# A change to a kernel

A Trainium2 kernel in raw Bass. Each change is traced through the code before it is run; then its result is given, and at the end why.

## The inputs

From the reference program:

~~~python
kernel_name = 'mk_macaron_d1_jaxref_r4_fe6fb5'
~~~

The reference program's inputs, by name, type and shape:

~~~text
L0_attn_u: float32 [2, 1024, 512]
L0_attn_W_in: float32 [2320, 512]
L0_attn_conv_w: float32 [1280, 1, 4]
L0_attn_conv_b: float32 [1280]
L0_attn_dt_bias: float32 [16]
L0_attn_A_log: float32 [16]
L0_attn_D: float32 [16]
L0_attn_norm_w: float32 [1024]
L0_attn_W_out: float32 [512, 1024]
L0_ffn_W_router: float32 [512, 8]
L0_ffn_We_gate: float32 [8, 512, 352]
L0_ffn_We_up: float32 [8, 512, 352]
L0_ffn_We_down: float32 [8, 352, 512]
L0_ffn_Ws_gate: float32 [512, 704]
L0_ffn_Ws_up: float32 [512, 704]
L0_ffn_Ws_down: float32 [704, 512]
~~~

## The kernel

This version passes the check below. Parts that the changes do not touch are left out, as marked.

~~~python
import concourse.bass as bass
from concourse import mybir
P = 128
D = 512
KD = D // P
TOK = 2048
NT = TOK // P
NB = 4
TB = NT // NB
BATCH = 2
BPB = NB // BATCH
TPB = NT // BATCH
NE = 8
FE = 352
NS = 2
# ... lines 16 to 21 left out
SJ = NS * NB // 2
# ... lines 23 to 29 left out
TILES = [(2 * BIG + t // 3, 1) if t % 3 == 2 else (2 * (t - t // 3), 2) for t in range(NTL)]
STEPS = [(j, a) for j, (_, count) in enumerate(TILES) for a in range(count)]
assert len(STEPS) == SLOTS and sorted(s + a for s, c in TILES for a in range(c)) == list(range(SLOTS))
# ... lines 33 to 43 left out
NF = len(FCH)
HEADS = 16
HD = 64
DI = HEADS * HD
KI = DI // P
NCH = 10
TAPS = 4
# ... lines 51 to 61 stand in the diff
class Chain:
    def __init__(self, eng, sem):
        self.eng, self.sem, self.count, self.turn = eng, sem, 0, 0
    def mark(self, ins):
        ins.then_inc(self.sem, 1)
        self.count += 1
    def join(self):
        self.eng.wait_ge(self.sem, self.turn + self.count)
    def step(self, ins):
        self.mark(ins)
        self.join()
    def enter(self, i, per_turn):
        self.turn, self.start, self.per_turn = i * per_turn, self.count, per_turn
    def leave(self, turns):
        assert self.count - self.start == self.per_turn, self.count - self.start
        self.count += (turns - 1) * self.per_turn
        self.turn = 0
# ... lines 79 to 84 stand in the diff
    def sb(name, shape, dt=F):
        return nc.alloc_sbuf_tensor(name, shape, dt)
    def sem(name):
        return nc.alloc_semaphore(name)
    def each(ap, n):
        return ap.rearrange("p (a o) -> p a o", o=1).broadcast_to([P, ap.shape[1], n])
    def some(ap, n):
        return ap.rearrange("p (o a) -> p o a", o=1).broadcast_to([P, n, ap.shape[1]])
    X = sb("X", [P, NT, D])
    ident = sb("ident", [P, P])
# ... lines 95 to 113 left out
    r_sum = sb("r_sum", [P, NT, NE], B16)
# ... lines 115 to 122 left out
    stri_b = sb("stri_b", [P, P], B16)
    cw = sb("cw", [P, NCH, TAPS + 1])
    hp = sb("hp", [P, 3 * HEADS])
    nw = sb("nw", [P, KI])
    negA = sb("negA", [P, HEADS])
    tri = sb("tri", [P, P])
# ... lines 129 to 135 stand in the diff
        def place(name, shape, dt=F):
            size = {F: 4, R: 4, U32: 4, B16: 2, F16: 2}[dt]
            for n in shape[1:]:
# ... lines 139 to 147 left out
    d_lo[0] = ff("d_lo0", [P, NF, D], R)
# ... lines 149 to 153 left out
    d_hi = ff("d_hi", [P, 2, NF, D], R)
    for m in range(1, RING):
        d_lo[m] = ff(f"d_lo{m}", [P, NF, D], R)
# ... lines 157 to 160 left out
    gate = ff("gate", [P, 2, D])
    hT = ff("hT", [P, 2, NF, D], R)
    xn = ff("xn", [P, NT, D])
    xs0 = ff("xs0", [P, 2, KD, D], R)
    xs1 = ff("xs1", [P, 2, KD, D], R)
    xs = [xs0, xs1]
    xn_at, xs0_at, xs1_at = (t[:].tensor.manual_sbuf_range[0] for t in (xn, xs0, xs1))
# ... lines 168 to 177 left out
    assert r_out[:].tensor.manual_sbuf_range[1] <= r_idx[:].tensor.manual_sbuf_range[0]
    assert r_in[:].tensor.manual_sbuf_range[1] <= r_cmp[:].tensor.manual_sbuf_range[0]
    oh_lo = nc.alloc_sbuf_tensor_at("oh_lo", [P, OHB, OHN, P], F16, offset=r_a[:].tensor.manual_sbuf_range[0])
    oh_hi = nc.alloc_sbuf_tensor_at("oh_hi", [P, OHB, OHN, SLOTS], F16, offset=oh_lo[:].tensor.manual_sbuf_range[1])
    assert oh_hi[:].tensor.manual_sbuf_range[1] <= 229376
    XG = 6
    xg = nc.alloc_sbuf_tensor_at("xg", [P, XG, D], F, offset=xn_at)
    yg = nc.alloc_sbuf_tensor_at("yg", [P, 2, TOPK, D], F, offset=xn_at + 8 * D * 2)
    ys = nc.alloc_sbuf_tensor_at("ys", [P, 2, 2, D], F, offset=xs0_at)
    xgT = nc.alloc_sbuf_tensor_at("xgT", [P, 2, 2, KD, P], R, offset=xs0_at + 8 * D * 2)
    mx = placer(arena)
    NQ = TB * HEADS
    zs = mx("zs", [P, TB, DI])
    wo = mx("wo", [P, 2, KI, D], R)
    xc = mx("xc", [P, NCH, D])
    y = mx("y", [P, 2, DI])
    L = mx("L", [P, HEADS, P])
    GB = mx("GB", [P, 2 * P])
    Bt = GB[:, P:2 * P]
    xdt = mx("xdt", [P, DI])
    xw = mx("xw", [P, DI])
    xD = mx("xD", [P, DI])
    dtT = xD[0:HEADS, 0:D]
    ysq = mx("ysq", [P, DI], B16)
    d_x = mx("d_x", [P, NQ])
    d_e = mx("d_e", [P, NQ])
    d_z = mx("d_z", [P, NQ])
    d_q = mx("d_q", [P, NQ])
    d_p = mx("d_p", [P, NQ])
    dts = mx("dts", [P, NQ])
    d_a = mx("d_a", [P, NQ])
    ncs = mx("ncs", [P, NQ])
    w_raw = mx("w_raw", [P, 2, KD, WU])
    S = mx("S", [P, 2, DI])
    acc = mx("acc", [P, 2, D])
    xn_m = acc
    yT = mx("yT", [P, 2, KI, P], R)
    wdt_raw = mx("wdt_raw", [P, KD, HEADS])
    wdt = mx("wdt", [P, 2, KD, HEADS], R)
    halo = mx("halo", [P, NCH, TAPS - 1])
    ssq = mx("ssq", [P, 2])
    rs = mx("rs", [P, 2])
    aparts = mx("aparts", [P, 3, NQ], B16)
# ... lines 221 to 226 stand in the diff
    pre = mx_x("pre", [P, 2, TAPS - 1 + D])
    place_of = lambda t: t[:].tensor.manual_sbuf_range
# ... lines 229 to 235 stand in the diff
    s_x = [sem(f"s_x{b}") for b in range(NB)]
    s_const = sem("s_const")
    c_pool = sem("c_pool")
    c_dve = sem("c_dve")
# ... lines 240 to 244 left out
    s_bf = sem("s_bf")
# ... lines 246 to 307 left out
    m_raw = [sem(f"m_raw{q}") for q in range(2)]
    m_whi = sem("m_whi")
    m_wlo = sem("m_wlo")
    m_cp = sem("m_cp")
    m_pre = sem("m_pre")
# ... lines 313 to 317 left out
    m_dx = sem("m_dx")
    m_de = sem("m_de")
    m_ap = sem("m_ap")
    m_cs = sem("m_cs")
    m_ncs = sem("m_ncs")
# ... lines 323 to 329 stand in the diff
    m_Bt = sem("m_Bt")
    m_xdt = sem("m_xdt")
    m_xD = sem("m_xD")
    m_xw = sem("m_xw")
    m_C = sem("m_C")
    m_yc = sem("m_yc")
    m_yd = sem("m_yd")
    m_M = sem("m_M")
    m_D = sem("m_D")
    m_Sd = sem("m_Sd")
    m_S = sem("m_S")
    m_E = sem("m_E")
    m_yi = sem("m_yi")
    m_yg = sem("m_yg")
    m_sq = sem("m_sq")
    m_rs = sem("m_rs")
    m_F = sem("m_F")
    m_yhi = sem("m_yhi")
    m_ylo = sem("m_ylo")
    m_out = sem("m_out")
    m_res = sem("m_res")
# ... lines 351 to 361 left out
    def wait_residual(eng, k):
# ... lines 363 to 366 left out
        elif k:
            eng.wait_ge(m_res, nm * NT)
    def loop_waits(eng, i):
        def after(s, n, each_turn, unit=1):
            if n <= 0:
                return
            eng.wait_ge(s, (i * each_turn + n) * unit)
        def settle(*sems):
            for s, each_turn in sems:
                eng.wait_ge(s, i * each_turn + each_turn)
        return after, settle
    block = nc.Block()
    with block:
        @block.sync
        def _(sp):
            def load_x(b):
                sp.dma_start(X[:, b * TB:(b + 1) * TB, :], x[:, b * TB:(b + 1) * TB, :]).then_inc(s_x[b], 16)
            load_x(0)
            for dst, src in ((wr, w_router), (cw, conv), (hp, heads), (nw, norm_w)):
                sp.dma_start(dst[:], src).then_inc(s_const, 16)
            def ffn(k):
                nf, nm = phase_counts(k)
                def load_piece(piece, e, s):
                    ds = bass.ds(e, 1)
                    to, arrived = raw_at[piece][s % RING][:], f_raw[piece][s % RING]
                    if piece == 0:
                        sp.dma_start(to, w_gate[ds].rearrange("o p c n -> p (o c) n")).then_inc(arrived, 16)
                    elif piece == 1:
                        sp.dma_start(to, w_up[ds].rearrange("o p c n -> p (o c) n")).then_inc(arrived, 16)
# ... lines 396 to 400 left out
                def used(piece, s):
                    if s < NS:
                        if piece < 2:
                            sp.wait_ge(f_gu, (nf * JOBS + (s + 1) * SJ // NS) * NF)
                        else:
                            sp.wait_ge(f_dn, (nf * 2 * SJ + (s + 1) * SJ // NS) * TB)
                    else:
                        sp.wait_ge((e_g, e_u, t_dn)[piece], nf * SLOTS + LAST[s - NS] + 1)
                def load(piece, s):
# ... lines 410 to 415 left out
                    else:
                        first, count = TILES[s - NS]
                        at = first + count - 1
                        load_piece(piece, sp.value_load(slot_e[0:1, at:at + 1], min_val=0, max_val=NE - 1), s)
                for piece in range(3):
                    if k and piece < 2:
                        sp.wait_ge(m_yg, nm * NT - 2 + piece)
                    elif k:
                        wait_residual(sp, k)
# ... lines 425 to 432 left out
                for b in range(NB):
                    sp.wait_ge(n_xn, nf * NT + (b + 1) * TB)
                    sp.dma_start(token_x[b * TB * P:(b + 1) * TB * P, :].rearrange("(a p) n -> p a n", p=P),
                                 xn[:, b * TB:(b + 1) * TB]).then_inc(d_xn, 16)
                sp.wait_ge(n_slot, 2 * (nf + 1))
# ... lines 438 to 440 left out
            def mixer(k):
                nf, _ = phase_counts(k)
                sp.wait_ge(t_dn, nf * SLOTS)
                sp.wait_ge(t_tp, nf * SLOTS)
                sp.wait_ge(b_tp, nf * 2 * TB)
                sp.dma_start(zs[:], w_out.rearrange("a p k n -> p a (k n)")).then_inc(m_wo_raw, 16)
# ... lines 447 to 461 stand in the diff
            shared, routed = nf * 2 * SJ * TB, nf * TOPK * NT
            def store(first, tiles):
                sp.dma_start(out[:, first:first + tiles, :], X[:, first:first + tiles, :]).then_inc(s_out, 16)
            sp.wait_ge(f_acc, shared - SJ * TB)
            for b in range(2):
                sp.wait_ge(g_add, routed - TOPK * (NT - (b + 1) * TB))
                store(b * TB, TB)
            sp.wait_ge(g_add, routed)
            sp.wait_ge(f_acc, shared - TB)
            store((2 + SECOND[2]) * TB, TB)
            for a in range(TB):
                sp.wait_ge(f_acc, shared - TB + a + 1)
                store((2 + SECOND[3]) * TB + a, 1)
            sp.wait_ge(s_out, (3 + TB) * 16)
        @block.gpsimd
        def _(pool):
            own = Chain(pool, c_pool)
            slot_rows = lambda c: bass.IndirectOffsetOnAxis(ap=slots[:, c:c + 1], axis=0)
# ... lines 480 to 489 left out
            own.mark(pool.memset(ident[:], 0.0))
            own.mark(pool.memset(tri[:], 1.0))
# ... lines 492 to 501 left out
            def ffn(k):
# ... lines 503 to 510 left out
                for b in range(NB):
                    if b or not nm:
                        pool.wait_ge(n_var, nf * NB + b + 1 - nm)
# ... lines 514 to 526 left out
                pool.wait_ge(d_xn, (nf + 1) * NB * 16)
# ... lines 528 to 546 left out
            def mixer(k):
# ... lines 548 to 552 left out
                pool.tensor_tensor(w_hl[:, 0, 1], w_raw[:, 0], w_hl[:, 0, 0].bitcast(F), ALU.subtract).then_inc(m_wlo, 1)
                for piece in range(2):
                    pool.wait_ge(m_wo_hi, piece + 1)
                    pool.tensor_tensor(wo[:, 1, 2 * piece:2 * piece + 2], zs[:, piece].rearrange("p (k n) -> p k n", k=2),
                                       wo[:, 0, 2 * piece:2 * piece + 2].bitcast(F), ALU.subtract).then_inc(m_wo_lo0, 1)
                pool.wait_ge(g_add, nf * TOPK * NT)
                def turn(i):
                    after, settle = loop_waits(pool, i)
                    pool.tensor_tensor(S[:, 0], zero[:].broadcast_to([P, DI]), zero[:].broadcast_to([P, DI]), ALU.add)\
                        .then_inc(m_zero, 1)
                    def unit_lo(w):
                        after(m_whi, w + 1, BPB * NWU)
                        pool.tensor_tensor(w_hl[:, w % 2, 1], w_raw[:, w % 2], w_hl[:, w % 2, 0].bitcast(F),
                                           ALU.subtract).then_inc(m_wlo, 1)
                    def rms(n):
# ... lines 568 to 571 left out
                        pool.tensor_tensor(rs[:, it], rs[:, it], mhalf[:, 0:1], ALU.pow).then_inc(m_rs, 1)
                    for j in range(BPB):
# ... lines 574 to 578 left out
                        for q in range(TB):
# ... lines 580 to 592 left out
                            pool.tensor_tensor(xw[:].rearrange("p (h d) -> p h d", d=HD),
                                               xdt[:].rearrange("p (h d) -> p h d", d=HD),
                                               each(wd[:, hq], HD), ALU.mult).then_inc(m_xw, 1)
# ... lines 596 to 599 left out
                            pool.tensor_tensor(y[:, n % 2], y[:, n % 2], xD[:], ALU.add).then_inc(m_yd, 1)
                            after(m_yi, n + 1, TPB)
                            after(m_z, 8 * (j + 1), 8 * BPB)
                            pool.tensor_tensor(y[:, n % 2], y[:, n % 2], zs[:, q], ALU.mult).then_inc(m_yg, 1)
# ... lines 604 to 612 left out
        def _(act):
# ... lines 614 to 616 left out
            def split_hi(dst, src, signal):
                act.activation(dst, src, ACT.Copy).then_inc(signal, 1)
            def norm_w_out(chunks):
                act.wait_ge(m_wo_raw, 16)
                for c in chunks:
                    w = zs[:, c // 2, c % 2 * D:(c % 2 + 1) * D]
                    act.activation(w, w, ACT.Copy, scale=nw[:, c:c + 1]).then_inc(m_wo_n, 1)
# ... lines 624 to 626 left out
            def ffn(k):
# ... lines 628 to 639 left out
                def x_copy(t):
# ... lines 641 to 644 left out
                    act.activation(tmpT[t % 2][:], bank[5 + t % 3][:], ACT.Copy).then_inc(n_cp, 1)
# ... lines 646 to 672 left out
                def result(n):
                    j, a = STEPS[n]
                    first, count = TILES[j]
# ... lines 676 to 679 left out
                    act.activation(ys[:, q, a], bank[Y + n % 2][:], ACT.Copy).then_inc(t_y, 1)
# ... lines 681 to 689 left out
                for job in range(SJ):
# ... lines 691 to 702 left out
                    if job == 0:
                        act.wait_ge(n_sh, nf + 1)
                        act.activation(r_b[:], r_a[:], ACT.Exp).then_inc(n_ex, 1)
# ... lines 706 to 740 left out
            def mixer(k):
# ... lines 742 to 744 left out
                act.wait_ge(m_raw[0], 16)
# ... lines 746 to 748 left out
                def turn(i):
                    after, settle = loop_waits(act, i)
# ... lines 751 to 759 left out
                    def conv_in(n, c):
# ... lines 761 to 765 left out
                        act.activation(acc[:, c % 2], b[:], ACT.Identity, bias=cw[:, c, TAPS:TAPS + 1],
                                       scale=cw[:, c, TAPS - 1:TAPS]).then_inc(m_pre, 1)
# ... lines 768 to 770 left out
                    def y_hi(n):
                        for half in range(2):
                            after(m_F, 2 * n + half + 1, 2 * TPB)
                            after(m_out, n, TPB)
                            split_hi(yT[:, 0, 4 * half:4 * half + 4],
                                     bank[6 + half][:].rearrange("p (c t) -> p c t", c=4), m_yhi)
                    def squares(n):
                        after(m_yg, n + 1, TPB)
                        after(m_rs, n - 1, TPB)
                        after(m_sq, n, TPB)
                        act.activation(ysq[:], y[:, n % 2], ACT.Square, accum_out=ssq[:, n % 2:n % 2 + 1]).then_inc(m_sq, 1)
                    for j in range(BPB):
                        for u in range(NWU):
                            w = j * NWU + u
                            unit_hi(w + 1)
                            if u < 5:
                                for c in (2 * u, 2 * u + 1):
                                    n = j * NCH + c
                                    conv_in(n, c)
                                    if c == 1:
                                        after(m_D, j * TB, TPB)
# ... lines 792 to 796 left out
                                if u == 1:
                                    after(m_dtT, j + 1, BPB)
                                    after(m_yd, j * TB, TPB)
                                    act.activation(dtT, bank[3][0:HEADS, :], ACT.Copy).then_inc(m_dtc, 1)
# ... lines 801 to 818 stand in the diff
                        act.activation(ecs[:], cs, ACT.Exp)
                        act.activation(dec[:], tot, ACT.Exp)
                        act.activation(wd[:], d_p[:], ACT.Exp).then_inc(m_dec, 1)
# ... lines 822 to 838 stand in the diff
                                squares(n - 1)
                            act.wait_ge(l_tp, i * TPB + (n + TB + 1))
                            split_hi(xb[:, 0, :, q * P:(q + 1) * P], bank[3][:].rearrange("p (c t) -> p c t", c=KD), l_hi)
# ... lines 842 to 848 stand in the diff
                with act.Fori(0, BATCH) as i:
                    turn(i)
            for k, what in enumerate(PLAN):
                (ffn if what == "ffn" else mixer)(k)
        @block.vector
        def _(dve):
            own = Chain(dve, c_dve)
# ... lines 856 to 865 left out
            def ln_scale(dst, xt, s):
                return dve.tensor_scalar(dst, xt, mv[:, s, 0:1], rstd[:, s:s + 1], ALU.subtract, ALU.mult)
            def lo_half(hl_lo, value, hl_hi, signal):
                dve.tensor_tensor(hl_lo, value, hl_hi.bitcast(F), ALU.subtract).then_inc(signal, 1)
            def ffn(k):
# ... lines 871 to 878 left out
                def block_scale(b):
                    if b or not nm:
                        dve.wait_ge(n_rstd, nf * NB + b + 1 - nm)
# ... lines 882 to 890 left out
                def shift_logits():
# ... lines 892 to 894 left out
                    dve.tensor_tensor(r_a[:], logits, each(r_1[:], NE), ALU.subtract).then_inc(n_sh, 1)
                def choose():
# ... lines 897 to 912 left out
                    dve.tensor_tensor(r_sum[:], r_msk[:, 0:NT], r_msk[:, NT:2 * NT], ALU.add).then_inc(n_msk, 1)
# ... lines 914 to 971 left out
                def one_hots(group):
                    buf = group % OHB
                    if group >= OHB:
                        dve.wait_ge(n_place_g, nf * (GROUPS - 1) + group - OHB + 1)
# ... lines 976 to 1009 left out
                def add_routed(t):
                    dve.wait_ge(g_y[t % 2], (nf * NT // 2 + t // 2 + 1) * TOPK * 16)
                    for slot in range(TOPK):
                        residual_written()
                        dve.scalar_tensor_tensor(X[:, t, :], yg[:, t % 2, slot], r_val[:, slot, t:t + 1], X[:, t, :],
                                                 ALU.mult, ALU.add).then_inc(g_add, 1)
# ... lines 1016 to 1091 left out
                for job in range(SJ):
                    v = (SJ + job) * NF + 1
                    to_mixer = job == SJ - 1 and PLAN[k + 1:k + 2] == ("mixer",)
                    for c in range(NF):
# ... lines 1096 to 1108 left out
                        first = (job * NF + c - 2) * 2
# ... lines 1110 to 1116 left out
            def mixer(k):
                nf, nm = phase_counts(k)
                wait_residual(dve, k)
                def turn(i):
                    after, settle = loop_waits(dve, i)
# ... lines 1122 to 1129 left out
                    def residual(n):
# ... lines 1131 to 1133 left out
                        dve.scalar_tensor_tensor(xt, bank[2][:], rs[:, n % 2:n % 2 + 1], xt,
                                                 ALU.mult, ALU.add).then_inc(m_res, 1)
                    for j in range(BPB):
# ... lines 1137 to 1150 left out
                        def softplus():
                            three = lambda t: t[:].rearrange("p (q h) -> p q h", h=HEADS)
                            after(m_dtp, j + 1, BPB)
                            own.step(dve.tensor_tensor(three(d_x), bank[2][:, 0:NQ].rearrange("p (q h) -> p q h", h=HEADS),
                                                       some(hp[:, 0:HEADS], TB), ALU.add))
                            own.step(dve.tensor_scalar(d_q[:], d_x[:], -1.0, None, ALU.mult))
                            dve.tensor_tensor(d_z[:], d_x[:], d_q[:], ALU.min).then_inc(m_dx, 1)
                        def log1p():
                            three = lambda t: t[:].rearrange("p (q h) -> p q h", h=HEADS)
                            after(m_de, j + 1, BPB)
                            own.step(dve.tensor_scalar(d_q[:], d_e[:], 2.0, None, ALU.add))
                            own.step(dve.reciprocal(d_p[:], d_q[:]))
                            own.step(dve.tensor_tensor(d_z[:], d_e[:], d_p[:], ALU.mult))
                            own.step(dve.tensor_tensor(d_q[:], d_z[:], d_z[:], ALU.mult))
                            own.step(dve.tensor_scalar(d_p[:], d_q[:], LOG1P[-1], None, ALU.mult))
                            for c in reversed(LOG1P[:-1]):
                                own.step(dve.scalar_tensor_tensor(d_p[:], d_p[:], c, d_q[:], ALU.add, ALU.mult))
                            own.step(dve.scalar_tensor_tensor(d_p[:], d_p[:], 1.0, d_z[:], ALU.add, ALU.mult))
                            own.step(dve.tensor_scalar(d_x[:], d_x[:], 0.0, None, ALU.max))
                            own.step(dve.scalar_tensor_tensor(dts[:], d_p[:], 2.0, d_x[:], ALU.mult, ALU.add))
                            own.step(dve.tensor_tensor(three(d_a), three(dts), some(negA[:], TB), ALU.mult))
                            own.step(dve.tensor_scalar(d_a[:], d_a[:], -1.0, DECAY_FLOOR, ALU.mult, ALU.max))
                            own.step(dve.tensor_copy(aparts[:, 0], d_a[:]))
                            own.step(dve.tensor_tensor(d_q[:], d_a[:], aparts[:, 0], ALU.subtract))
                            own.step(dve.tensor_copy(aparts[:, 1], d_q[:]))
                            own.step(dve.tensor_tensor(d_a[:], d_q[:], aparts[:, 1], ALU.subtract))
                            dve.tensor_copy(aparts[:, 2], d_a[:]).then_inc(m_ap, 1)
                        for c in range(NCH):
# ... lines 1179 to 1181 left out
                            if j and c == 3:
                                residual(j * TB - 1)
                            if c == NCH - 3:
                                softplus()
                        log1p()
                        after(m_cs, j + 1, BPB)
                        own.step(dve.tensor_scalar(ncs[:], bank[2][:, NQ:2 * NQ], -1.0, None, ALU.mult))
                        dve.tensor_tensor(d_p[:], bank[2][:, 2 * NQ:3 * NQ], ncs[:], ALU.add).then_inc(m_ncs, 1)
                        for q in range(TB):
                            n = j * TB + q
                            hq = slice(q * HEADS, (q + 1) * HEADS)
                            HB = HEADS // 2
                            nxt = i * TPB + (n + TB)
                            if j == BPB - 1:
# ... lines 1196 to 1207 stand in the diff
                                if half == 0:
                                    own.mark(ins)
                            ins.then_inc(m_xdt, 1)
                            if q >= 1:
                                y_lo(n - 1)
                            after(m_yd, n, TPB)
                            for half in range(2):
                                hs = slice(half * DI // 2, (half + 1) * DI // 2)
                                ins = dve.tensor_tensor(heads_of(xD[:, hs]), heads_of(bank[4 + half][:]),
                                                        each(hp[:, 2 * HEADS + half * HB:2 * HEADS + (half + 1) * HB], HD),
                                                        ALU.mult)
                                if half == 0:
                                    own.mark(ins)
                            ins.then_inc(m_xD, 1)
# ... lines 1222 to 1232 stand in the diff
                            after(m_dec, j + 1, BPB)
                            after(m_F, 2 * (n - 1), 2 * TPB)
                            after(m_sq, n - 1, TPB)
                            for half in range(2):
                                hs = slice(half * DI // 2, (half + 1) * DI // 2)
                                ins = dve.tensor_tensor(heads_of(y[:, n % 2, hs]), heads_of(bank[6 + half][:]),
                                                        each(ecs[:, q * HEADS + half * HB:q * HEADS + (half + 1) * HB], HD),
# ... lines 1240 to 1246 left out
                            after(m_D, n + 1, TPB)
                            after(m_Sd, n + 1, TPB)
# ... lines 1249 to 1255 stand in the diff
                            dve.tensor_tensor(y[:, n % 2, DI // 2:DI], y[:, n % 2, DI // 2:DI], bank[7][:], ALU.add)\
# ... lines 1257 to 1263 stand in the diff
                    lo_half(wo[:, 1, 2 * piece:2 * piece + 2], zs[:, piece].rearrange("p (k n) -> p k n", k=2),
                            wo[:, 0, 2 * piece:2 * piece + 2], m_wo_lo1)
                dve.wait_ge(m_wdt_hi, 1)
                lo_half(wdt[:, 1], wdt_raw[:], wdt[:, 0], m_wdt_lo)
                own_steps = 2 * TB + NCH * (TAPS - 2) + 2 + 21 + 1 + TB * 5
                with dve.Fori(0, BATCH) as i:
                    own.enter(i, BPB * own_steps + NCH * (2 * BPB - 1))
                    turn(i)
                own.leave(BATCH)
            dve.wait_ge(s_ready, READY)
# ... lines 1274 to 1281 stand in the diff
        def _(pe):
            pe.wait_ge(s_ready, READY)
            pe.wait_ge(s_bf, 1)
            pe.wait_ge(s_const, 64)
            pe.matmul(bank[0][:, 0:P], ones_b[:], tri_b[:], start=True, stop=True)
            pe.matmul(bank[0][:, P:P + NT], tri_b[:], ones_b[:, 0:NT], start=True, stop=True).then_inc(s_iota, 1)
            def ffn(k):
# ... lines 1289 to 1291 left out
                def transpose(bk, src, signal):
                    for c in range(KD):
                        ins = pe.transpose(bank[bk][:, c * P:(c + 1) * P], src[:, c * P:(c + 1) * P], ident[:])
# ... lines 1295 to 1352 left out
                def row(n, bk):
                    pe.wait_ge(t_xg[n % XG], (nf * len(range(n % XG, SLOTS, XG)) + n // XG + 1) * 16)
                    transpose(bk, xg[:, n % XG], t_tp)
                def place(part):
                    for group in GROUPS_AT[part // 2] if part % 2 else ():
                        if group == 0:
                            pe.wait_ge(f_acc, n_acc + PLACE_JOB * TB)
                        pe.wait_ge(n_oh, nf * GROUPS + group + 1)
# ... lines 1361 to 1363 left out
                        ins.then_inc(n_place if group == GROUPS - 1 else n_place_g, 1)
# ... lines 1365 to 1490 left out
            def mixer(k):
                def turn(i):
                    after, settle = loop_waits(pe, i)
                    def y_features(n):
                        after(m_yg, n + 1, TPB)
                        for half in range(2):
                            for c in range(4):
                                ins = pe.transpose(bank[6 + half][:, c * P:(c + 1) * P],
                                                   y[:, n % 2, (4 * half + c) * P:(4 * half + c + 1) * P], ident[:])
                            ins.then_inc(m_F, 1)
                    def project(n):
# ... lines 1502 to 1505 left out
                        after(m_res, n, TPB)
                        m = 0
                        for half in range(2):
                            after(m_ylo, 2 * n + half + 1, 2 * TPB)
                            for c in range(4 * half, 4 * half + 4):
                                for hy, hw in HALVES:
                                    ins = pe.matmul(bank[2][:], yT[:, hy, c], wo[:, hw, c],
# ... lines 1513 to 1518 stand in the diff
                            w = j * NWU + u
                            after(m_wlo, w + 1, BPB * NWU)
                            wt = w_hl[:, w % 2]
                            if u < 5:
# ... lines 1523 to 1529 stand in the diff
                                    m = 0
                                    for kc in range(KD):
# ... lines 1532 to 1540 left out
                                if u == 1:
                                    pe.wait_ge(m_wdt_lo, 1)
                                    for m, (kc, (hw, hx)) in enumerate([(c, h) for c in range(KD) for h in HALVES]):
                                        ins = pe.matmul(bank[3][0:HEADS, :], wdt[:, hw, kc], xb[:, hx, kc],
                                                        start=(m == 0), stop=(m == 3 * KD - 1))
                                    ins.then_inc(m_dtT, 1)
                                if u == 2:
                                    after(m_dtc, j + 1, BPB)
                                    after(m_res, j * TB, TPB)
                                    for q in range(TB):
                                        ins = pe.matmul(bank[2][:, q * HEADS:(q + 1) * HEADS], dtT[:, q * P:(q + 1) * P],
# ... lines 1552 to 1557 stand in the diff
                                        wait_residual(pe, k)
                                        after(m_ylo, 2 * j * TB, 2 * TPB)
                                        after(m_yi, j * TB, TPB)
                                    else:
                                        after(m_z, n - 1, 8 * BPB)
                                    for q in (2 * half, 2 * half + 1):
                                        m = 0
                                        for kc in range(KD):
                                            for hx, hw in HALVES:
                                                ins = pe.matmul(bank[6 + half][:, (q % 2) * WU:(q % 2 + 1) * WU],
                                                                xb[:, hx, kc, q * P:(q + 1) * P], wt[:, hw, kc],
# ... lines 1569 to 1600 stand in the diff
                            after(m_dtc, j + 1, BPB)
                            pe.wait_ge(l_lo, i * TPB + (n + TB))
                            pe.matmul(bank[3][:, 0:P], xc[:, 0, tt], xc[:, 1, tt], start=True, stop=True)
                            pe.transpose(bank[3][:, P:2 * P], xc[:, 0, tt], ident[:]).then_inc(m_G, 1)
                            after(m_S, n, TPB)
                            for half in range(2):
                                for c in range(4):
# ... lines 1608 to 1618 stand in the diff
                            after(m_ylo, 2 * n, 2 * TPB)
                            if q == 0:
                                after(m_z, 8 * (j + 1), 8 * BPB)
                            for half in range(2):
                                ins = pe.matmul(bank[6 + half][:], xc[:, 1, tt], S[:, n % 2, half * 512:(half + 1) * 512],
                                                start=True, stop=True)
# ... lines 1625 to 1630 stand in the diff
                            ins.then_inc(l_tp, 1)
                            after(m_xw, n + 1, TPB)
                            after(m_xD, n + 1, TPB)
                            for half in range(2):
                                ins = pe.matmul(bank[4 + half][:], Bt, xw[:, half * 512:(half + 1) * 512],
                                                start=True, stop=True)
                            ins.then_inc(m_D, 1)
                            after(m_yc, n + 1, TPB)
                            for g in range(HG):
                                after(m_M, HG * n + g + 1, HG * TPB)
# ... lines 1641 to 1650 stand in the diff
            for k, what in enumerate(PLAN):
                (ffn if what == "ffn" else mixer)(k)
def arrange(inputs):
# ... lines 1654 to 1658 left out
    def experts(routed, shared):
        half = shared.shape[1] // NS
        return np.concatenate([routed, shared.reshape(D, NS, half).transpose(1, 0, 2)])
    x = a["L0_attn_u"].reshape(NT, P, D).transpose(1, 0, 2)
    w_in = a["L0_attn_W_in"].T
    units = np.concatenate([w_in[:, 2 * DI:2 * DI + 2 * P], w_in[:, DI:2 * DI], w_in[:, :DI]], axis=1)
    units = by_rows(units.reshape(D, NWU, WU).transpose(1, 0, 2))
    taps = np.concatenate([a["L0_attn_conv_w"].reshape(-1, TAPS), a["L0_attn_conv_b"][:, None]], axis=1)
    taps = np.concatenate([taps[DI:], taps[:DI]]).reshape(NCH, P, TAPS + 1).transpose(1, 0, 2)
    heads = np.concatenate([a["L0_attn_dt_bias"], a["L0_attn_A_log"], a["L0_attn_D"]])
    w_out = by_rows(a["L0_attn_W_out"].T)
    return {
# ... lines 1671 to 1674 left out
        "w_down": np.concatenate([a["L0_ffn_We_down"], a["L0_ffn_Ws_down"].reshape(NS, FE, D)]),
        "w_in": units,
        "w_dt": by_rows(w_in[:, 2 * DI + 2 * P:]),
        "conv": taps,
        "heads": np.broadcast_to(heads, (P, heads.size)),
# ... lines 1680 to 1696 left out
~~~

## The check

Each version is built for the chip and then run in the instruction-level simulator with its race detector on. The run must end, and the outputs must be finite and agree with the reference within bounds. A version can fail by a data race, a semaphore race, a deadlock, NaN or inf, wrong values, a read of memory that it has not written, or a refusal by the build. The simulator fills memory that was never written with NaN and refuses most reads of bytes that still belong to an earlier tile.

## Change 1, to the kernel above

~~~diff
--- before.py
+++ after.py
@@ -51,11 +51,11 @@
 WU = 256
 NWU = 9
 HG = 4
+CS_UNIT = 7
 GH = HEADS // HG
 EPS = 1e-5
 ROUTE = 0.5
 DECAY_FLOOR = -120.0
-MASKED = -30000.0
 HALVES = [(0, 0), (0, 1), (1, 0)]
 LOG1P = [1.0 / (2 * k + 1) for k in range(1, 9)]
 PLAN = ("ffn", "mixer", "ffn")
@@ -79,6 +79,7 @@
 def program(nc, x, w_router, w_gate, w_up, w_down, w_in, w_dt, conv, heads, norm_w, w_out, out):
     token_x = nc.dram_tensor("token_x", (TOK, D), mybir.dt.float32, kind="Internal").ap()
     routed_y = nc.dram_tensor("routed_y", (SLOTS * P, D), mybir.dt.float32, kind="Internal").ap()
+    cs_rows = nc.dram_tensor("cs_rows", (TB * HEADS, P), mybir.dt.float32, kind="Internal").ap()
     F, R, B16, U32 = mybir.dt.float32, mybir.dt.float32r, mybir.dt.bfloat16, mybir.dt.uint32
     F16 = mybir.dt.float16
     ACT, ALU, AX = mybir.ActivationFunctionType, mybir.AluOpType, mybir.AxisListType
@@ -129,7 +130,6 @@
     tri_b = sb("tri_b", [P, P], B16)
     ones_b = sb("ones_b", [P, P], B16)
     ident_b = sb("ident_b", [P, P], B16)
-    mask_b = sb("mask_b", [P, P], B16)
     arena = nc.sbuf_base
     def placer(start):
         at = [(start + 63) // 64 * 64]
@@ -221,6 +221,7 @@
     ecs = mx("ecs", [P, NQ])
     dec = mx("dec", [P, NQ])
     wd = mx("wd", [P, NQ])
+    csT = mx("csT", [P, P])
     xb = xs0
     mx_x = placer(xs1_at)
     w_hl = mx_x("w_hl", [P, 2, 2, KD, WU], R)
@@ -229,7 +230,7 @@
     assert place_of(zs)[1] <= place_of(d_lo[0])[1] and place_of(wo)[1] <= place_of(u_hi)[1]
     assert place_of(w_raw)[0] == place_of(xg)[0] and place_of(w_raw)[1] <= place_of(yg)[0]
     assert place_of(acc)[0] >= place_of(yg)[1] and place_of(xgT)[1] <= xs1_at
-    assert place_of(wdt_raw)[0] >= xn_at + 3 * TB * D * 4 and place_of(wd)[1] <= xs0_at
+    assert place_of(wdt_raw)[0] >= xn_at + 3 * TB * D * 4 and place_of(csT)[1] <= xs0_at
     assert place_of(g_lo[0])[1] <= place_of(zs)[0] + 2 * DI * 4 and place_of(u_lo[0])[1] <= place_of(zs)[0] + 3 * DI * 4
     assert place_of(w_hl) == place_of(xs1)
     bank = [nc.alloc_psum_tensor(f"bank{i}", [P, 512], F) for i in range(8)]
@@ -323,7 +324,10 @@
     m_dec = sem("m_dec")
     m_zp = sem("m_zp")
     m_z = sem("m_z")
-    m_B = sem("m_B")
+    m_csT = sem("m_csT")
+    m_rows = sem("m_rows")
+    m_Lraw = [sem(f"m_Lraw{g}") for g in range(HG)]
+    m_Gm = sem("m_Gm")
     m_L = sem("m_L")
     m_G = sem("m_G")
     m_xt = sem("m_xt")
@@ -447,15 +451,28 @@
                 for j in range(2):
                     sp.dma_start(w_raw[:, j], w_in[j]).then_inc(m_raw[j], 16)
                 sp.dma_start(wdt_raw[:], w_dt).then_inc(m_wdt, 16)
-                with sp.Fori(0, BPB * NWU - 1) as i:
-                    for q in range(2):
-                        w = i * 2 + 2 + q
-                        sp.wait_ge(m_wlo, w - 1)
-                        u = sp.snap(w % NWU)
-                        sp.dma_start(w_raw[:, q], w_in[bass.ds(u, 1), :, :, :].rearrange("o p c n -> p (o c) n"))\
-                            .then_inc(m_raw[q], 16)
-                sp.wait_ge(m_wlo, BATCH * BPB * NWU - 1)
-                sp.dma_start(w_raw[:, 0], w_in[0]).then_inc(m_raw[0], 16)
+                def unit(w):
+                    sp.wait_ge(m_wlo, w - 1)
+                    sp.dma_start(w_raw[:, w % 2], w_in[w % NWU]).then_inc(m_raw[w % 2], 16)
+                def decay_rows(n):
+                    for g in range(HG):
+                        if n:
+                            sp.wait_ge(m_E, HG * (n - 1) + g + 1)
+                        first = n % TB * HEADS + g * GH
+                        row = cs_rows[first:first + GH, :].rearrange("(o r) n -> o (r n)", o=1)
+                        sp.dma_start(L[:, g * GH:(g + 1) * GH].rearrange("p h t -> p (h t)"),
+                                     row.broadcast_to([P, GH * P])).then_inc(m_Lraw[g], 16)
+                for b in range(NB):
+                    for u in range(NWU):
+                        if u == NWU - 1:
+                            sp.wait_ge(m_csT, b + 1)
+                            sp.dma_start(cs_rows, csT[0:NQ, :]).then_inc(m_rows, 16)
+                        w = b * NWU + u + 2
+                        if w <= NB * NWU:
+                            unit(w)
+                    sp.wait_ge(m_rows, (b + 1) * 16)
+                    for q in range(TB):
+                        decay_rows(b * TB + q)
             for k, what in enumerate(PLAN):
                 (ffn if what == "ffn" else mixer)(k)
             nf, _ = phase_counts(len(PLAN))
@@ -801,18 +818,20 @@
                             else:
                                 if u == 5:
                                     conv_out(j * NCH + NCH - 1, NCH - 1)
+                                    after(m_dx, j + 1, BPB)
+                                    act.activation(d_e[:], d_z[:], ACT.Exp).then_inc(m_de, 1)
                                     act.wait_ge(m_wo_lo0, 2)
                                     act.wait_ge(m_wo_lo1, 2)
                                     after(m_yg, j * TB, TPB)
+                                if u == CS_UNIT:
+                                    after(m_cs, j + 1, BPB)
+                                    act.activation(csT[0:NQ, :], bank[2][0:NQ, 3 * NQ:3 * NQ + P], ACT.Copy).then_inc(m_csT, 1)
                                 for half in range(2):
                                     n = j * 8 + (u - 5) * 2 + half
                                     after(m_zp, n + 1, 8 * BPB)
                                     act.activation(zs[:, 2 * half:2 * half + 2, (u - 5) * WU:(u - 4) * WU],
                                                    bank[6 + half][:].rearrange("p (q n) -> p q n", q=2),
                                                    ACT.Silu).then_inc(m_z, 1)
-                                if u == 6:
-                                    after(m_dx, j + 1, BPB)
-                                    act.activation(d_e[:], d_z[:], ACT.Exp).then_inc(m_de, 1)
                         after(m_cs, j + 1, BPB)
                         after(m_ncs, j + 1, BPB)
                         cs, tot = bank[2][:, NQ:2 * NQ], bank[2][:, 2 * NQ:3 * NQ]
@@ -822,17 +841,15 @@
                         for q in range(TB):
                             n = j * TB + q
                             for g in range(HG):
-                                after(m_B, HG * n + g + 1, HG * TPB)
-                                after(m_E, n, TPB)
+                                after(m_Lraw[g], n + 1, TPB, unit=16)
                                 for h in range(g * GH, (g + 1) * GH):
-                                    ins = act.activation(L[:, h], bank[g % 2][:, (h % GH) * P:(h % GH + 1) * P], ACT.Exp,
+                                    ins = act.activation(L[:, h], L[:, h], ACT.Exp,
                                                          bias=ncs[:, q * HEADS + h:q * HEADS + h + 1])
                                 ins.then_inc(m_L, 1)
                                 if g == 0:
                                     after(m_G, n + 1, TPB)
                                     after(m_D, n, TPB)
-                                    after(m_M, HG * n, HG * TPB)
-                                    act.activation(GB[:], bank[3][:, 0:2 * P], ACT.Copy).then_inc(m_Bt, 1)
+                                    act.activation(Bt, bank[3][:, P:2 * P], ACT.Copy).then_inc(m_Bt, 1)
                                 if g == 1 and q >= 1:
                                     y_hi(n - 1)
                             if q >= 1:
@@ -842,7 +859,7 @@
                     y_hi(TPB - 1)
                     squares(TPB - 1)
                     settle((m_zp, 8 * BPB), (m_conv, BPB * NCH), (m_xc, BPB * NCH),
-                           (m_yg, TPB), (m_D, TPB), (m_E, TPB), (m_M, HG * TPB), (m_rs, TPB), (m_sq, TPB),
+                           (m_yg, TPB), (m_D, TPB), (m_E, HG * TPB), (m_M, HG * TPB), (m_rs, TPB), (m_sq, TPB),
                            (m_out, TPB), (m_yd, TPB))
                 act.wait_ge(m_wdt, 16)
                 split_hi(wdt[:, 0], wdt_raw[:], m_wdt_hi)
@@ -1196,12 +1213,14 @@
                                 nxt = dve.snap(nxt % NT)
                             x_next = X[:, bass.ds(nxt, 1), :].rearrange("p o n -> p (o n)")
                             ln_stats([x_next], [q], l_var)
+                            after(m_G, n + 1, TPB)
+                            dve.tensor_tensor(GB[:, 0:P], bank[3][:, 0:P], tri[:], ALU.mult).then_inc(m_Gm, 1)
                             for half in range(2):
                                 hs = slice(half * DI // 2, (half + 1) * DI // 2)
                                 after(m_xt, 2 * n + half + 1, 2 * TPB)
                                 if half == 0:
                                     after(m_xw, n, TPB)
-                                    after(m_E, n, TPB)
+                                    after(m_E, HG * n, HG * TPB)
                                 ins = dve.tensor_tensor(heads_of(xdt[:, hs]), heads_of(bank[4 + half][:]),
                                                         each(dts[:, q * HEADS + half * HB:q * HEADS + (half + 1) * HB], HD),
                                                         ALU.mult)
@@ -1222,11 +1241,11 @@
                             dve.wait_ge(l_rstd, i * TPB + (n + TB + 1))
                             dve.wait_ge(l_tp, i * TPB + (n + TB - 1))
                             ln_scale(xn_m[:, q % 2], x_next, q).then_inc(l_xn, 1)
-                            after(m_Bt, n + 1, TPB)
+                            after(m_Gm, n + 1, TPB)
                             for g in range(HG):
                                 after(m_L, HG * n + g + 1, HG * TPB)
-                                dve.tensor_tensor(L[:, g * GH:(g + 1) * GH], L[:, g * GH:(g + 1) * GH],
-                                                  some(GB[:, 0:P], GH), ALU.mult).then_inc(m_M, 1)
+                                dve.scalar_tensor_tensor(L[:, g * GH:(g + 1) * GH], L[:, g * GH:(g + 1) * GH], 1.0,
+                                                         some(GB[:, 0:P], GH), ALU.min, ALU.mult).then_inc(m_M, 1)
                             if q >= 1:
                                 residual(n - 1)
                             after(m_C, n + 1, TPB)
@@ -1249,7 +1268,7 @@
                             new = S[:, (n + 1) % 2]
                             own.mark(dve.tensor_tensor(new[:, 0:DI // 2], new[:, 0:DI // 2], bank[4][:], ALU.add))
                             dve.tensor_tensor(new[:, DI // 2:DI], new[:, DI // 2:DI], bank[5][:], ALU.add).then_inc(m_S, 1)
-                            after(m_E, n + 1, TPB)
+                            after(m_E, HG * (n + 1), HG * TPB)
                             after(m_yd, n + 1, TPB)
                             own.mark(dve.tensor_tensor(y[:, n % 2, 0:DI // 2], y[:, n % 2, 0:DI // 2], bank[6][:],
                                                        ALU.add))
@@ -1257,7 +1276,7 @@
                                 .then_inc(m_yi, 1)
                     y_lo(TPB - 1)
                     residual(TPB - 1)
-                    settle((m_xw, TPB), (m_yd, TPB), (m_E, TPB), (m_F, 2 * TPB), (m_sq, TPB), (m_out, TPB),
+                    settle((m_xw, TPB), (m_yd, TPB), (m_E, HG * TPB), (m_F, 2 * TPB), (m_sq, TPB), (m_out, TPB),
                            (m_yg, TPB), (l_tp, TPB))
                 for piece in range(2, 4):
                     dve.wait_ge(m_wo_hi, piece + 1)
@@ -1274,8 +1293,7 @@
             own.mark(dve.tensor_copy(tri_b[:], tri[:]))
             own.mark(dve.tensor_copy(ident_b[:], ident[:]))
             own.mark(dve.memset(ones_b[:], 1.0))
-            own.mark(dve.tensor_tensor(stri_b[:], tri[:], ident[:], ALU.subtract))
-            dve.tensor_scalar(mask_b[:], tri[:], 1.0, -MASKED, ALU.subtract, ALU.mult).then_inc(s_bf, 1)
+            dve.tensor_tensor(stri_b[:], tri[:], ident[:], ALU.subtract).then_inc(s_bf, 1)
             for k, what in enumerate(PLAN):
                 (ffn if what == "ffn" else mixer)(k)
         @block.tensor
@@ -1513,6 +1531,16 @@
                                                     start=(m == 0), stop=(m == 3 * KI - 1))
                                     m += 1
                         ins.then_inc(m_out, 1)
+                    def decays(j):
+                        after(m_ap, j + 1, BPB)
+                        for dst, mat in ((1, tri_b), (2, ones_b)):
+                            for p in range(3):
+                                pe.matmul(bank[2][:, dst * NQ:(dst + 1) * NQ], mat[:], aparts[:, p],
+                                          start=(p == 0), stop=(p == 2))
+                        for p in range(3):
+                            ins = pe.matmul(bank[2][0:NQ, 3 * NQ:3 * NQ + P], aparts[:, p], tri_b[:],
+                                            start=(p == 0), stop=(p == 2))
+                        ins.then_inc(m_cs, 1)
                     for j in range(BPB):
                         pe.wait_ge(l_lo, i * TPB + (j + 1) * TB)
                         for u in range(NWU):
@@ -1523,7 +1551,6 @@
                                 for c in (2 * u, 2 * u + 1):
                                     n = j * NCH + c
                                     if c < 2:
-                                        after(m_L, HG * j * TB, HG * TPB)
                                         after(m_pre, j * NCH, BPB * NCH)
                                     else:
                                         after(m_pre, n - 1, BPB * NCH)
@@ -1552,6 +1579,8 @@
                                                         ident[0:HEADS, 0:HEADS], start=True, stop=True)
                                     ins.then_inc(m_dtp, 1)
                             else:
+                                if u == CS_UNIT:
+                                    decays(j)
                                 for half in range(2):
                                     n = j * 8 + (u - 5) * 2 + half
                                     if u == 5:
@@ -1569,32 +1598,9 @@
                                                                 start=(m == 0), stop=(m == 3 * KD - 1))
                                                 m += 1
                                     ins.then_inc(m_zp, 1)
-                        after(m_ap, j + 1, BPB)
-                        for dst, mat in ((1, tri_b), (2, ones_b)):
-                            for p in range(3):
-                                ins = pe.matmul(bank[2][:, dst * NQ:(dst + 1) * NQ], mat[:], aparts[:, p],
-                                                start=(p == 0), stop=(p == 2))
-                        ins.then_inc(m_cs, 1)
-                        def decays(n, q, g):
-                            if q == 0 and g < 2:
-                                after(m_pre, (j + 1) * NCH, BPB * NCH)
-                            else:
-                                after(m_L, HG * n + g - 1, HG * TPB)
-                            dst = bank[g % 2]
-                            pe.matmul(dst[:].rearrange("p (h t) -> p h t", h=GH), ident_b[:], some(mask_b[:], GH),
-                                      start=True, stop=False)
-                            for h in range(GH):
-                                col = q * HEADS + g * GH + h
-                                for p in range(3):
-                                    ins = pe.matmul(dst[:, h * P:(h + 1) * P],
-                                                    aparts[:, p, col:col + 1].broadcast_to([P, P]), tri_b[:],
-                                                    start=False, stop=(h == GH - 1 and p == 2))
-                            ins.then_inc(m_B, 1)
                         for q in range(TB):
                             n = j * TB + q
                             tt = slice(q * P, (q + 1) * P)
-                            decays(n, q, 0)
-                            decays(n, q, 1)
                             if q == 0:
                                 after(m_xc, (j + 1) * NCH, BPB * NCH)
                             after(m_Bt, n, TPB)
@@ -1608,11 +1614,8 @@
                                     ins = pe.transpose(bank[4 + half][:, c * P:(c + 1) * P],
                                                        xc[:, 2 + 4 * half + c, tt], ident[:])
                                 ins.then_inc(m_xt, 1)
-                            decays(n, q, 2)
                             if q >= 1:
                                 y_features(n - 1)
-                            decays(n, q, 3)
-                            if q >= 1:
                                 project(n - 1)
                             pe.wait_ge(m_zero, i + 1)
                             after(m_yi, n, TPB)
@@ -1625,6 +1628,7 @@
                             ins.then_inc(m_C, 1)
                             pe.wait_ge(l_xn, i * TPB + (n + TB + 1))
                             after(m_Bt, n + 1, TPB)
+                            after(m_Gm, n + 1, TPB)
                             for c in range(KD):
                                 ins = pe.transpose(bank[3][:, c * P:(c + 1) * P], xn_m[:, q % 2, c * P:(c + 1) * P],
                                                    ident[:])
@@ -1641,10 +1645,10 @@
                                 for h in range(g * GH, (g + 1) * GH):
                                     ins = pe.matmul(bank[6 + h // 8][:, (h % 8) * HD:(h % 8 + 1) * HD], L[:, h],
                                                     xdt[:, h * HD:(h + 1) * HD], start=True, stop=True)
-                            ins.then_inc(m_E, 1)
+                                ins.then_inc(m_E, 1)
                     y_features(TPB - 1)
                     project(TPB - 1)
-                    settle((m_S, TPB), (m_L, HG * TPB), (m_pre, BPB * NCH), (m_res, TPB), (m_ylo, 2 * TPB),
+                    settle((m_S, TPB), (m_pre, BPB * NCH), (m_res, TPB), (m_ylo, 2 * TPB),
                            (m_yi, TPB), (m_Bt, TPB), (m_z, 8 * BPB), (m_dec, BPB), (l_lo, TPB))
                 with pe.Fori(0, BATCH) as i:
                     turn(i)
~~~

### Trace

1. The hunks, in order.
- `CS_UNIT = 7` is new; `MASKED` and `mask_b` go.
- `cs_rows` is a new DRAM tensor (64 x 128). `csT` is a new SBUF tensor [128,128] fp32, and the `xs0_at` assert is restated for it.
- Semaphores: `m_B` goes; `m_csT`, `m_rows`, four `m_Lraw` and `m_Gm` come.
- SP: the unit loop is unrolled, a store of `csT` is added, and broadcast loads into `L` are added.
- ACT: the `d_e` Exp moves to unit 5, a `csT` copy is added at unit 7, Exp on `L` works in place, and only `Bt` is copied from bank 3.
- DVE: `GB` is the masked product from bank 3, and M becomes min then mult. `m_E` thresholds are scaled by HG.
- PE: `decays(j)` moves into unit 7 and adds a third product. The old per-group bank 0/1 products go. `m_E` counts per group, an `m_Gm` wait is added, and the `m_L` waits go.

2. Does `csT` fit below `xs0_at`? `w_raw` starts at `xn_at`. The bytes are 8192 (`w_raw`), 8192 (`S`), 4096 (`acc`) and 8192 (`yT`), so `wdt_raw` starts at 28672, above the required 24576. Then come 256 + 512 + 128 + 64 + 64 + 384 + 3*256 + 512 = 2688, ending at 31360. `xn` holds 32768 bytes, so the assert holds.

3. Is the transposed sum the right matrix? `cs` is tri_b.T @ aparts, [t, col]. The new product has `aparts[:, p]` [128,64] stationary and `tri_b` moving, giving [col, t] in bank 2 columns 192:320, partitions 0:64. Row `n % TB * HEADS + g * GH` is column q*16+h. Four rows of 128 make a 512-element row for `L[:, 4g:4g+4]`. Shapes and values agree. `start=(p == 0)` clears bits across the bank, but each earlier group there is already finished.

4. SP unit loads. Old code loaded w = 2..35, then unit 36. New code: b=0,u=0 gives w=2, waiting `m_wlo` 1; b=1,u=3 gives w=14, waiting 13; b=3,u=7 gives w=36, waiting 35, with index 36 % 9 = 0; u=8 gives 37 and is skipped. `w_raw[:, w % 2]` was last used by unit w-2, whose low half is counted by w-1. This matches the old thresholds.

5. Can SP block the units that `csT` needs? At u=8 it waits `m_csT >= b+1`. ACT copies `csT` at its unit 7 after `unit_hi(9b+8)`; SP loaded 9b+8 at u=6. PE at unit 7 needs unit 9b+7 and `m_ap`. `m_ap` needs `m_de`, now issued by ACT at unit 5 after `conv_out` of channel 9. DVE runs `softplus()` at c=7, before channel 9, so `m_dx` comes first. While SP sits in `decay_rows`, ACT has at most `unit_hi(9b+9)` outstanding, loaded at u=7. No cycle.

6. `L` overwritten early? For n > 0 the load waits `m_E >= HG*(n-1)+g+1`. The increment is now inside the g loop, so n=1,g=0 waits 1, n=5,g=2 waits 19, and n=15,g=3 waits 60. PE reads a group only after `m_M`, so DVE's read and the Exp precede it too. For n=0 the `m_csT` chain orders the load behind the ffn users.

7. `m_Lraw[g]`: ACT waits (8i+n+1)*16. The load for n+1 needs E(n,g), which follows ACT's wait for n, so no two loads share the semaphore in flight. The Trainium skill warns about exactly that sharing; the chain closes it.

8. Reuse of DRAM and `csT`. The load reads `cs_rows` after `m_rows >= (b+1)*16`, the full count. The next store waits `m_csT >= b+2`, signalled by ACT after it waited for all 16 loads of block b. Those loads also follow completion of the previous store, so rewriting `csT` is ordered.

9. `m_E` users. DVE uses HG*n, HG*(n+1) and settles on HG*TPB; ACT settles on HG*TPB. Every printed user is scaled. The DVE `own_steps` count is unaffected, because the new product signals `m_Gm`, not `own`.

10. Bank 3. PE signals `m_G`; DVE reads columns 0:128 and ACT reads 128:256, then PE overwrites after both `m_Bt` and `m_Gm` reach n+1. Data are ordered. The two reads are not ordered with each other, and bank 2 has the same shape: after `m_cs` ACT copies `csT` while DVE reads for `ncs`. The Trainium skill's PSUM page says such same-bank reads collide on silicon. No printed line orders them; whether the race detector counts read against read is not shown. This remains a real risk.

11. DVE's `GB` rewrite for n+1 follows its wait `m_E >= HG*(n+1)`, so earlier M reads are complete. M reads `GB` after `m_Gm`. The wait on `m_G` at the start of q needs `l_lo` from step n-1 and no DVE result of step n, so it does not cycle. `scalar_tensor_tensor` has SBUF operands; the new `tensor_tensor` has one PSUM input. Both are legal.

12. Values without the -30000 mask. For t < s, cs_t - cs_s is positive, and Exp may overflow to inf in `L` if cumulative decay passes about 88. `ALU.min` with 1.0 turns inf into 1, and the masked `GB` gives exact 0 there. For t >= s the exponent is at most rounding above 0, so the clamp leaves the value. Outputs stay finite. An intermediate inf is possible, depending on inputs in lines not printed.

13. Removed waits. Banks 0/1 now hold only conv results, guarded by `m_pre`; the `m_L` waits served the deleted products. `s_bf` now rides on `stri_b`, the last DVE constant write.

14. Weighing: counts, buffer reuse and queue order all close. What remains open is an intermediate inf cleaned by the clamp, and ACT/DVE reads of one PSUM bank with no write. The riskiest new access is the DMA into `L`, closed by the per-group `m_E` wait. The forecast is a pass, with doubt from steps 10 and 12.

Verdict before the run: it passes the check (chance of passing: 62 in 100).

### Result

The version failed with a data race.

~~~text
PsumBankConflict: PSUM bank conflict (core 0): Activation READ(bank2) and the earlier DVE READ(bank2) both use PSUM bank 2, partitions 0-31, and nothing orders them: the earlier instruction is DVE instruction #612 and engine Activation is only synchronized with DVE instructions through #611.
Prior Instruction I-7532 : DVE TensorScalarPtr wait:S[m_cs]>=R[DVE_tmp_7399] out=[dt.float32@ncs_108_set:[[64, 128], [1, 64]]] in=[dt.float32@bank2_set+64:[[512, 128], [1, 64]], -1] op0=AluOpType.mult reverse0=False op1=AluOpType.bypass reverse1=False apply_transpose=False is_tensor_scalar_addr=False is_scalar_tensor_tensor=False is_tensor_tensor_scan=False negate_second_output=False  update:S[c_dve]++1
Current Instruction I-4888 : ACT Activation wait:S[m_cs]>=R[Activation_tmp_4775] out=[dt.float32@csT_122_set:[[128, 64], [1, 128]]] in=[dt.float32@bank2_set+192:[[512, 64], [1, 128]], 0, 1, 0] func=ActivationFunctionType.Copy  update:S[m_csT]++1
~~~

## Trying a fix

Step 10 found this: in bank 2, ACT's `csT` copy is unordered against DVE #612, the `ncs` read, since ACT is synchronized only through #611. A repair can order the readers: ACT awaits `m_ncs`; in bank 3 its `Bt` copy likewise awaits `m_Gm`.

~~~diff
--- before.py
+++ after.py
@@ -826,4 +826,5 @@
                                 if u == CS_UNIT:
                                     after(m_cs, j + 1, BPB)
+                                    after(m_ncs, j + 1, BPB)
                                     act.activation(csT[0:NQ, :], bank[2][0:NQ, 3 * NQ:3 * NQ + P], ACT.Copy).then_inc(m_csT, 1)
                                 for half in range(2):
@@ -850,4 +851,5 @@
                                     after(m_G, n + 1, TPB)
                                     after(m_D, n, TPB)
+                                    after(m_Gm, n + 1, TPB)
                                     act.activation(Bt, bank[3][:, P:2 * P], ACT.Copy).then_inc(m_Bt, 1)
                                 if g == 1 and q >= 1:
~~~

`m_ncs` follows both DVE reads of bank 2, and `m_Gm` follows the DVE read of bank 3, so each pair is ordered. DVE reaches both signals without the ACT copy that now waits, so no cycle appears. No count or space changes. The remaining doubt is a fault that this one hid: the possible inf in `L`, or an ordering through a line left out. A pass is likelier than not. Chance of passing: 77 in 100.

The patched version produced NaN or inf.

~~~text
NonfiniteError: dt.float32@L_95_set+1920:[[2048, 128], [1, 128]]_acted has 7 nonfinite elements, 0.042724609375%
~~~

### A second try, on top of the first

The first fault is gone: no PSUM conflict is reported, and a second one that it hid now shows. The message names 7 nonfinite elements in an activation output at `L` plus 1920; 1920 / 128 is head 15, and 7 of 128 * 128 = 16384 elements is the printed 0.0427 per cent. The in-place Exp takes cs_t - cs_s. Where t < s that is positive, and with the -30000 mask deleted nothing bounds it, so fp32 Exp overflows. `ALU.min` acts only afterwards on DVE, and the output is already refused. Step 12 noted the inf but wrongly let it pass. A repair must bound the exponent before Exp. Holding cs in `ncs` lets ACT form Relu(cs_s - cs_t), wait for it, and take Exp of its negative; unmasked values keep their exponent.

~~~diff
--- before.py
+++ after.py
@@ -329,4 +329,5 @@
     m_Lraw = [sem(f"m_Lraw{g}") for g in range(HG)]
     m_Gm = sem("m_Gm")
+    m_Lx = sem("m_Lx")
     m_L = sem("m_L")
     m_G = sem("m_G")
@@ -845,7 +846,10 @@
                                 after(m_Lraw[g], n + 1, TPB, unit=16)
                                 for h in range(g * GH, (g + 1) * GH):
-                                    ins = act.activation(L[:, h], L[:, h], ACT.Exp,
+                                    ins = act.activation(L[:, h], L[:, h], ACT.Relu, scale=-1.0,
                                                          bias=ncs[:, q * HEADS + h:q * HEADS + h + 1])
-                                ins.then_inc(m_L, 1)
+                                ins.then_inc(m_Lx, 1)
+                                after(m_Lx, HG * n + g + 1, HG * TPB)
+                                group = L[:, g * GH:(g + 1) * GH]
+                                act.activation(group, group, ACT.Exp, scale=-1.0).then_inc(m_L, 1)
                                 if g == 0:
                                     after(m_G, n + 1, TPB)
@@ -1205,6 +1209,6 @@
                         log1p()
                         after(m_cs, j + 1, BPB)
-                        own.step(dve.tensor_scalar(ncs[:], bank[2][:, NQ:2 * NQ], -1.0, None, ALU.mult))
-                        dve.tensor_tensor(d_p[:], bank[2][:, 2 * NQ:3 * NQ], ncs[:], ALU.add).then_inc(m_ncs, 1)
+                        own.step(dve.tensor_scalar(ncs[:], bank[2][:, NQ:2 * NQ], 1.0, None, ALU.mult))
+                        dve.tensor_tensor(d_p[:], bank[2][:, 2 * NQ:3 * NQ], ncs[:], ALU.subtract).then_inc(m_ncs, 1)
                         for q in range(TB):
                             n = j * TB + q
~~~

Every exponent is now at most 0, so Exp cannot overflow, and `tri` still zeroes the masked entries in `GB`. `d_p` remains total minus cs. `m_Lx` rises once per group and is awaited by ACT itself, which adds no cycle; `m_L` and `own` keep their counts. The risks are one more semaphore, a use of `ncs` in left-out lines, and a further fault not yet reached. A pass is likelier than not. Chance of passing: 82 in 100.

The patched version passed the check.

The run confirms that both messages are gone; the patched version was not run on a chip. The patch cures both faults and keeps the change. It gives up the overlap of the ACT and DVE reads in bank 2 and in bank 3, which the rule below forbids; the bank 3 hunk was not tested alone. The extra PE wait on `m_Gm` and the clamp `ALU.min` look redundant now. That no left-out line uses `ncs` was a guess, named as a risk.

## Why change 1 failed

Two rules decide the case. By the PSUM page, two engines on one bank and quadrant need an order, reads and disjoint columns included; colliding reads raise an error and mostly return wrong data, so a chip is harmed when these reads overlap in time. Before the change, the ACT reads of `cs` and `tot` stood behind `after(m_ncs, j + 1, BPB)`, and ACT alone copied `GB` from bank 3.

The second rule is the check's: an activation's own output must be finite, even where a later instruction would clamp it. By the code, `ALU.min` makes such an inf 1 and the masked `GB` is zero there, so this part of the patch answers the check; no run showed a wrong output from the inf. The deleted `mask_b` product had kept that Exp in range.

The trace in hindsight. Step 10 left its pair open: "whether the race detector counts read against read is not shown." The step itself had just told that such reads collide, and the check fails data races, so the tie should have gone to failure; step 14 let it rest as "ACT/DVE reads of one PSUM bank with no write". The bank 3 pair in the same step breaks the same rule, but no run reported it: the first run stopped at bank 2, and the first try mended both.

Step 12 foresaw the inf and weighed only whether "Outputs stay finite". The second run confirmed that the inputs do overflow Exp, and that the check refuses the inf inside `L`, before `ALU.min` can act.

To carry over. When a change adds or moves a PSUM access, list every other engine's accesses to that bank and quadrant that could run beside it, reads and disjoint columns included, and require that waits, direct or through other engines, order each pair. When it removes a mask ahead of an Exp whose exponent can then overflow, this check needs the exponent bounded before the Exp; a clamp on the result comes too late.
